# Index staging and gather pacing: one per-group index tile and semaphore in place of two half tiles and a separate wait for buffer reuse

A Trainium2 kernel in raw Bass, reviewed for correctness before it was run.

## The reference

~~~python
import numpy as np
import jax
import jax.numpy as jnp
def _softmax(x, axis=-1):
    return jax.nn.softmax(x, axis=axis)
def _gelu(x):
    return jax.nn.gelu(x, approximate=True)
def _silu(x):
    return jax.nn.silu(x)
def _sigmoid(x):
    return jax.nn.sigmoid(x)
def _layernorm(x, axis=-1, eps=1e-05):
    m = jnp.mean(x, axis=axis, keepdims=True)
    v = jnp.var(x, axis=axis, keepdims=True)
    return (x - m) / jnp.sqrt(v + eps)
def _scatter_add(tgt, idx, src, axis=0):
    return tgt.at[idx].add(src)
def _segment_sum(src, seg, n):
    return jax.ops.segment_sum(src, seg, n)
kernel_name = 'mk_gnn_preln_d1_gnn_r8_cac31f'
def setup_inputs(seed: int=0):
    np.random.seed(seed)
    _w = jnp.asarray
    def _rec_inputs():
        import jax
        import jax.numpy as jnp
        _gk = jax.random.key(seed)
        x = -0.0003713 + 1 * jax.random.normal(jax.random.fold_in(_gk, 1), (6250, 128), jnp.float32)
        _s = jax.random.randint(jax.random.fold_in(_gk, 2), (50000,), 0, 6250, jnp.int32)
        _d = jax.random.randint(jax.random.fold_in(_gk, 3), (50000,), 0, 6250, jnp.int32)
        _loop = jnp.arange(6250, dtype=jnp.int32)
        src = jnp.concatenate([_s, _d, _loop])
        dst = jnp.concatenate([_d, _s, _loop])
        _o = jnp.argsort(dst, stable=True)
        src = src[_o]
        dst = dst[_o]
        edge_type_8 = jax.random.randint(jax.random.fold_in(_gk, 12), (106250,), 0, 8, jnp.int32)
        return (x, src, dst, edge_type_8)
    x, src, dst, edge_type_8 = _rec_inputs()
    def _L0_gnn_setup():
        import jax, jax.numpy as jnp
        import numpy as np
        N_NODES = 12500
        N_EDGES = 75000
        DIM = 128
        NUM_RELS = 8
        key = jax.random.key(seed)
        k_x, k_ei, k_et, k_w, k_root = jax.random.split(key, 5)
        x = jax.random.normal(k_x, (N_NODES, DIM), dtype=jnp.float32)
        edge_index = jax.random.randint(k_ei, (2, N_EDGES), 0, N_NODES, dtype=jnp.int64)
        edge_type = jax.random.randint(k_et, (N_EDGES,), 0, NUM_RELS, dtype=jnp.int64)
        W = jax.random.normal(k_w, (NUM_RELS, DIM, DIM), dtype=jnp.float32) * 0.05
        W_root = jax.random.normal(k_root, (DIM, DIM), dtype=jnp.float32) * 0.05
        bias = jnp.zeros((DIM,), dtype=jnp.float32)
        return {'x': x, 'W': W, 'W_root': W_root, 'bias': bias, 'edge_index': edge_index, 'edge_type': edge_type}
    _L0_gnn_all = _L0_gnn_setup()
    _L0_gnn_in = {k: v for k, v in _L0_gnn_all.items() if k in ('W', 'W_root', 'bias')}
    del _L0_gnn_all
    return {'x': x, 'src': src, 'dst': dst, 'edge_type_8': edge_type_8, 'L0_gnn_W': _L0_gnn_in['W'], 'L0_gnn_W_root': _L0_gnn_in['W_root'], 'L0_gnn_bias': _L0_gnn_in['bias']}
def reference(x, src, dst, edge_type_8, L0_gnn_W, L0_gnn_W_root, L0_gnn_bias):
    import jax
    import jax.numpy as jnp
    def _L0_gnn_ref(x, W, W_root, bias, edge_index, edge_type):
        import jax, jax.numpy as jnp
        import numpy as np
        N_NODES = 12500
        N_EDGES = 75000
        DIM = 128
        NUM_RELS = 8
        src = edge_index[0]
        dst = edge_index[1]
        n = x.shape[0]
        num_rels = W.shape[0]
        x_j = x[src]
        out = x @ W_root + bias
        for r in range(num_rels):
            m = (edge_type == r).astype(x.dtype)
            msg = x_j @ W[r] * m[:, None]
            agg = jax.ops.segment_sum(msg, dst, num_segments=n)
            cnt = jax.ops.segment_sum(m, dst, num_segments=n)
            out = out + agg / jnp.maximum(cnt, 1.0)[:, None]
        return out
    edge_index = jnp.stack([src, dst])
    h = jnp.maximum(_layernorm(x, axis=-1), 0.0)
    x = x + _L0_gnn_ref(h, L0_gnn_W, L0_gnn_W_root, L0_gnn_bias, edge_index, edge_type_8)
    return x
_drawn_inputs = setup_inputs
def setup_inputs(seed=0):
    import zlib
    import numpy as np
    out = dict(_drawn_inputs(seed))
    spreads = {'L0_gnn_bias': (0.0, 0.1)}
    factors = {}
    for name, (base, spread) in spreads.items():
        noise = np.random.default_rng([zlib.crc32(name.encode()), seed]).standard_normal(out[name].shape)
        drawn = base * np.exp(spread * noise) if base else spread * noise
        out[name] = jnp.asarray(drawn.astype(out[name].dtype))
    for name, factor in factors.items():
        out[name] = (out[name] * factor).astype(out[name].dtype)
    return out
~~~

## The kernel before

This version passed the check below.

Parts that the change does not touch are left out, as marked.

~~~python
from contextlib import ExitStack
from math import ceil, floor, sqrt
import numpy as np
import concourse.bass as bass
from concourse import mybir
P = 128
F = 128
R = 8
N = 6250
E = 106250
TILES = ceil(E / P)
GT = 3
GROUPS = 5
IT = GT * GROUPS
BLK = 112
ITERS = ceil(TILES / IT)
BLOCKS = ceil(N / BLK)
LAG = 2
GALL = ceil(TILES / GT)
LASTN = N - (BLOCKS - 1) * BLK
RING = 5
LIVE = 4
SEG = BLK * R
CHUNKS = ceil(TILES / P)
ROWS_L = TILES - (CHUNKS - 1) * P
EDGES_L = E - (TILES - 1) * P
PAD_DST = -1
EPS = 1e-5
NODES_PER_TILE = N * P / E
FLAT = 6.0
def window(j):
    a, b = j * NODES_PER_TILE, (j + 1) * NODES_PER_TILE
    spread = lambda nodes: FLAT * sqrt(nodes * N / E)
    return max(0, floor(a - spread(a))), ceil(b + 1 + spread(b))
WINDOWS = [window(j) for j in range(GT)]
WIN = WINDOWS[-1][1] * R
OHW = max(b - a for a, b in WINDOWS) * R
SPAN = RING * BLK * R
TRASH = BLOCKS * SEG
OWN_AT = 3
INV_STEPS = 5
IDX_A = 8
PARTS = 3
CHECKS = 2 * GT + 4
VW = F + 4
assert 2 * WIN <= 512 and BLOCKS == ITERS and GALL * GT == TILES
def rgcn(nc, x, src, dst, etype, w, w_root, bias, out):
    f32, bf16, i32 = mybir.dt.float32, mybir.dt.bfloat16, mybir.dt.int32
    ALU, ACT, AX = mybir.AluOpType, mybir.ActivationFunctionType, mybir.AxisListType
    sums = nc.dram_tensor("segment_sums", [TRASH + P, VW], f32, kind="Internal").ap()
    with ExitStack() as ctx:
        def sb(name, shape, dt=f32):
            return ctx.enter_context(nc.sbuf_tensor(name, shape, dt))
        def pb(name, shape, dt=f32):
            return ctx.enter_context(nc.psum_tensor(name, shape, dt))
        def sem(name):
            return ctx.enter_context(nc.semaphore(name))
        e_rows_i = sb("e_rows_i", [P, 3, CHUNKS, P], i32)
        e_rows = sb("e_rows", [P, 3, CHUNKS, P])
        src_i = sb("src_i", [P, CHUNKS * P], i32)
        dst_f = sb("dst_f", [P, CHUNKS * P])
        type_f = sb("type_f", [P, CHUNKS * P])
        seg_f = sb("seg_f", [P, CHUNKS * P])
        rel_f = sb("rel_f", [P, GALL * GT])
        base8 = sb("base8", [P, GALL])
        base_i = sb("base_i", [1, GALL], i32)
        idx_a = sb("idx_a", [P, IDX_A], i32)
        idx_b = sb("idx_b", [P, IT - IDX_A], i32)
        xg = sb("xg", [P, IT, F])
        hg = sb("hg", [P, IT, F])
        onehot = sb("onehot", [P, IT, OHW])
        stats = sb("stats", [P, GROUPS, GT + 1, 6])
        mv = sb("mv", [P, GROUPS, GT + 1, 2])
        std = sb("std", [P, GROUPS, GT + 1])
        rstd = sb("rstd", [P, GROUPS, GT + 1])
        nmr = sb("nmr", [P, GROUPS, GT + 1])
        ring = sb("ring", [P, 2, SPAN + WIN])
        means = sb("means", [P, R, BLK])
        x_own = sb("x_own", [P, F])
        h_own = sb("h_own", [P, F])
        hT = sb("hT", [P, BLK])
        cnt_row = sb("cnt_row", [1, SEG])
        inv = sb("inv", [BLK, R])
        rest = sb("rest", [BLK, R])
        inv_parts = sb("inv_parts", [BLK, PARTS, R], bf16)
        invT = sb("invT", [PARTS * R, BLK], bf16)
# ... lines 87 to 98 left out
        eps = sb("eps", [P, 1])
        lin8 = sb("lin8", [P, ITERS * GROUPS])
        dev8 = sb("dev8", [P, GALL])
        ext = sb("ext", [P, CHECKS])
        bad = sb("bad", [P, CHECKS])
        bad1 = sb("bad1", [P, 1])
        flag = sb("flag", [1, 1], i32)
        g_idx = sb("g_idx", [P, 1], i32)
        g_put = sb("g_put", [P, 1], i32)
        g_x = sb("g_x", [P, F])
        g_h = sb("g_h", [P, VW])
# ... lines 110 to 114 left out
        g_col = sb("g_col", [P, 8])
        g_row = sb("g_row", [P, 1])
        g_s = sb("g_s", [P, R, VW])
        g_c = sb("g_c", [P, R])
        acc = pb("acc", [P, GROUPS, 2, 256])
        fin = pb("fin", [P, 2, 512])
        zp = pb("zp", [P, 512])
        finT = fin[:, 0, :].bitcast(bf16)
        src0_in, consts_in = sem("src0_in"), sem("consts_in")
        edges_in = [sem("src_in"), sem("dst_in"), sem("type_in")]
        pads, ident_made, pick_made = sem("pads"), sem("ident_made"), sem("pick_made")
        iota_made, low_made = sem("iota_made"), sem("low_made")
        filled, first_zero = sem("filled"), sem("first_zero")
        table_loaded = sem("table_loaded")
        src0_f, dst_conv, type_conv, srcs_conv = sem("src0_f"), sem("dst_conv"), sem("type_conv"), sem("srcs_conv")
        src0_T, dst_T, type_T, srcs_T, base_T = sem("src0_T"), sem("dst_T"), sem("type_T"), sem("srcs_T"), sem("base_T")
        src0_i, srcs_i, type_sb, dst_sb = sem("src0_i"), sem("srcs_i"), sem("type_sb"), sem("dst_sb")
        seg_ready, base_ready, rel_ready = sem("seg_ready"), sem("base_ready"), sem("rel_ready")
        idxa_ready, idxb_ready = sem("idxa_ready"), sem("idxb_ready")
        gathered = [sem(f"gathered{j}") for j in range(IT)]
        passed = sem("passed")
        stats_done, aggr_done = sem("stats_done"), sem("aggr_done")
        std_ready, rstd_done, norm_ready = sem("std_ready"), sem("rstd_done"), sem("norm_ready")
        h_ready, onehot_ready = sem("h_ready"), sem("onehot_ready")
        group_summed, group_added = sem("group_summed"), sem("group_added")
        own_in, own_h, own_T, own_sb = sem("own_in"), sem("own_h"), sem("own_T"), sem("own_sb")
        fold_done, summed, slot_clear = sem("fold_done"), sem("summed"), sem("slot_clear")
        cnt_sb, cnt_T, inv_step, inv_ready = sem("cnt_sb"), sem("cnt_T"), sem("inv_step"), sem("inv_ready")
        inv_T, inv_sb, inv_spread = sem("inv_T"), sem("inv_sb"), sem("inv_spread")
        means_ready, z_done, y_ready, stored = sem("means_ready"), sem("z_done"), sem("y_ready"), sem("stored")
        check_step, bad_ready, bad_sum, flag_ready = sem("check_step"), sem("bad_ready"), sem("bad_sum"), sem("flag_ready")
        g_added, g_step, g_const = sem("g_added"), sem("g_step"), sem("g_const")
        g_idx_ready, g_gathered, g_var, g_std = sem("g_idx_ready"), sem("g_gathered"), sem("g_var"), sem("g_std")
        g_norm, g_h_ready, g_keys, g_spread = sem("g_norm"), sem("g_h_ready"), sem("g_keys"), sem("g_spread")
        g_eq_ready, g_summed, g_put_ready, g_put_written = (
            sem("g_eq_ready"), sem("g_summed"), sem("g_put_ready"), sem("g_put_written"))
        g_in, g_sums_in, g_means, g_T = sem("g_in"), sem("g_sums_in"), sem("g_means"), sem("g_T")
        g_own_T, g_own_sb, g_means_sb, g_z, g_y, g_stored = (
            sem("g_own_T"), sem("g_own_sb"), sem("g_means_sb"), sem("g_z"), sem("g_y"), sem("g_stored"))
        block = ctx.enter_context(nc.Block())
        def static(i, value=0):
            return isinstance(i, int) and i == value
        def tiles_in(i, q):
            return GT if not isinstance(i, int) else max(0, min(GT, TILES - i * IT - q * GT))
        def block_of(i, lag=LAG):
            return None if isinstance(i, int) and i < lag else i - lag
        def rows_of(b):
            return LASTN if static(b, BLOCKS - 1) else BLK
        def settled(eng):
            eng.sem_inc(passed, 1)
        def run_iterations(eng, iteration):
            for i in range(LAG + 2):
                iteration(i)
            with eng.Fori(LAG + 2, ITERS - 1) as i:
                iteration(i)
            iteration(ITERS - 1)
        acc_flat = acc[:, :, :, :].rearrange("p q a w -> p (q a w)")
        dstT = acc_flat[:, 0:CHUNKS * P]
# ... lines 173 to 177 left out
        def _(sp):
# ... lines 179 to 195 left out
            def store(b, n):
                sp.wait_ge(y_ready, b + 1)
                sp.dma_start(out[bass.ds(b * BLK, n), :], y[0:n, :]).then_inc(stored, 16)
            def load(b, n):
                sp.dma_start(x_own[0:n, :], x[bass.ds(b * BLK, n), :]).then_inc(own_in, 16)
            with sp.Fori(0, BLOCKS - 2) as b:
                store(b, BLK)
# ... lines 203 to 209 left out
            with sp.If(general):
# ... lines 211 to 213 left out
                def block_io(b, n, before):
                    if before is not None:
                        sp.wait_ge(g_stored, before)
                    sp.dma_start(g_s[0:n, :, :], sums[bass.ds(b * SEG, n * R), :]
                                 .rearrange("(n r) c -> n r c", r=R)).then_inc(g_sums_in, 16)
                    sp.dma_start(x_own[0:n, :], x[bass.ds(b * BLK, n), :]).then_inc(g_in, 16)
                    sp.wait_ge(g_y, b + 1)
                    sp.dma_start(out[bass.ds(b * BLK, n), :], y[0:n, :]).then_inc(g_stored, 16)
                block_io(0, BLK, None)
                with sp.Fori(1, BLOCKS - 1) as b:
                    block_io(b, BLK, 16 * b)
                block_io(BLOCKS - 1, LASTN, 16 * (BLOCKS - 1))
                sp.wait_ge(g_stored, 16 * BLOCKS)
                settled(sp)
        @block.gpsimd
        def _(pool):
            for a, v in ((0, 0), (1, PAD_DST), (2, 0)):
                nc.gpsimd.memset(e_rows_i[:, a, CHUNKS - 1, :], v).then_inc(pads, 1)
            nc.gpsimd.memset(ident[:, :], 0.0).then_inc(ident_made, 1)
            pool.wait_ge(ident_made, 1)
            nc.gpsimd.affine_select(out=ident[:, :], in_=ident[:, :], compare_op=ALU.not_equal, fill=1.0,
                                    base=0, pattern=[[-1, P]], channel_multiplier=1).then_inc(ident_made, 1)
            nc.gpsimd.iota(iota[:, :], [[1, WIN]], base=0, channel_multiplier=0,
                           allow_small_or_imprecise_dtypes=True).then_inc(iota_made, 1)
            def gathers(i, n):
                for j in range(n):
                    if j == 0:
                        pool.wait_ge(idxa_ready, i + 1)
                    if j == IDX_A:
                        pool.wait_ge(idxb_ready, i + 1)
                    if j % GT == 0 and not static(i):
                        pool.wait_ge(h_ready, IT * (i - 1) + j + GT)
                    if j % GT == 0 or j == IDX_A:
                        settled(pool)
                    at = idx_a[:, j:j + 1] if j < IDX_A else idx_b[:, j - IDX_A:j - IDX_A + 1]
                    nc.gpsimd.indirect_dma_start(
                        out=xg[:, j, :], out_offset=None, in_=x,
                        in_offset=bass.IndirectOffsetOnAxis(ap=at, axis=0)).then_inc(gathered[j], 16)
                    if static(i) and j == GT - 1:
                        nc.gpsimd.tensor_copy(ident_bf[:, :], ident[:, :]).then_inc(ident_made, 1)
                        nc.gpsimd.memset(pick[:, :, :], 0.0).then_inc(pick_made, 1)
                        for k in range(PARTS):
                            pool.wait_ge(pick_made, k + 1)
                            nc.gpsimd.affine_select(out=pick[:, :, :], in_=pick[:, :, :], compare_op=ALU.not_equal,
                                                    fill=1.0, base=-k * R, pattern=[[-1, R], [0, P]],
                                                    channel_multiplier=1).then_inc(pick_made, 1)
                        nc.gpsimd.iota(lin8[:, :], [[SEG, ITERS], [0, GROUPS]], base=-SEG, channel_multiplier=0,
                                       allow_small_or_imprecise_dtypes=True).then_inc(low_made, 1)
            gathers(0, IT)
            with pool.Fori(1, ITERS - 1) as i:
                gathers(i, IT)
            gathers(ITERS - 1, TILES - (ITERS - 1) * IT)
            pool.wait_ge(flag_ready, 1)
            general = pool.value_load(flag[0:1, 0:1], min_val=0, max_val=1)
            with pool.If(general):
                nc.gpsimd.memset(g_low[:, :], 1.0).then_inc(g_const, 1)
                pool.wait_ge(g_const, 1)
                nc.gpsimd.affine_select(out=g_low[:, :], in_=g_low[:, :], compare_op=ALU.is_gt, fill=0.0,
                                        base=0, pattern=[[-1, P]], channel_multiplier=1).then_inc(g_const, 1)
                nc.gpsimd.iota(g_row[:, :], [[1, 1]], base=TRASH, channel_multiplier=1,
                               allow_small_or_imprecise_dtypes=True).then_inc(g_const, 1)
                with pool.Fori(0, TILES) as t:
                    pool.wait_ge(g_idx_ready, t + 1)
                    settled(pool)
                    nc.gpsimd.indirect_dma_start(
                        out=g_x[:, :], out_offset=None, in_=x,
                        in_offset=bass.IndirectOffsetOnAxis(ap=g_idx[:, :], axis=0)).then_inc(g_gathered, 16)
                    pool.wait_ge(g_put_ready, t + 1)
                    settled(pool)
                    nc.gpsimd.indirect_dma_start(
                        out=sums, out_offset=bass.IndirectOffsetOnAxis(ap=g_put[:, :], axis=0),
                        in_=g_v[:, :], in_offset=None, compute_op=ALU.add).then_inc(g_added, 16)
        @block.scalar
        def _(act):
            flat = lambda v: v.rearrange("p c e -> p (c e)")
            act.wait_ge(filled, 1)
            nc.scalar.activation(std[:, 0, 0:1], eps[:, :], ACT.Sqrt).then_inc(table_loaded, 1)
            act.wait_ge(edges_in[2], 64)
            nc.scalar.activation(flat(e_rows[:, 2, :, :]), flat(e_rows_i[:, 2, :, :]), ACT.Copy).then_inc(type_conv, 1)
            act.wait_ge(type_T, 1)
            nc.scalar.activation(type_f[:, :], typeT, ACT.Copy).then_inc(type_sb, 1)
            act.wait_ge(edges_in[0], 48)
            nc.scalar.activation(flat(e_rows[:, 0, 1:CHUNKS, :]), flat(e_rows_i[:, 0, 1:CHUNKS, :]), ACT.Copy).then_inc(srcs_conv, 1)
            act.wait_ge(srcs_T, 1)
            nc.scalar.activation(src_i[:, P:], srcT, ACT.Copy).then_inc(srcs_i, 1)
            def stage(i, half):
                lo, to, ready = ((0, idx_a, idxa_ready), (IDX_A, idx_b, idxb_ready))[half]
                if static(i, 1):
                    act.wait_ge(src0_i, 1)
                    act.wait_ge(srcs_i, 1)
                nc.scalar.activation(to[:, :], src_i[:, bass.ds(i * IT + lo, to.shape[1])], ACT.Copy).then_inc(ready, 1)
            def deviations(k, q, lo, m):
                act.wait_ge(aggr_done, k + 1)
                nc.scalar.activation(std[:, q, lo:m], mv[:, q, lo:m, 1], ACT.Sqrt, bias=eps[:, :]).then_inc(std_ready, 1)
                act.wait_ge(norm_ready, k + 1)
            def normalise(i, q, n, own):
                g = i * GROUPS + q
                deviations(g if n else GALL, q, 0 if n else GT, GT + own)
                if n and not static(i):
                    act.wait_ge(group_summed, g - GROUPS + 1)
                for j in range(n):
                    t = q * GT + j
                    nc.scalar.activation(hg[:, t, :], xg[:, t, :], ACT.Relu, bias=nmr[:, q, j:j + 1],
                                         scale=rstd[:, q, j:j + 1]).then_inc(h_ready, 1)
            def counts_out(b):
                act.wait_ge(summed, b + 1)
                if not static(b):
                    act.wait_ge(cnt_T, b)
                nc.scalar.activation(cnt_row[:, :], ring[0:1, 1, bass.ds((b % RING) * SEG, SEG)],
                                     ACT.Copy).then_inc(cnt_sb, 1)
            def own(b, q):
                n = rows_of(b)
                if not static(b):
                    act.wait_ge(own_T, b)
                nc.scalar.activation(h_own[0:n, :], x_own[0:n, :], ACT.Relu, bias=nmr[0:n, q, GT:GT + 1],
                                     scale=rstd[0:n, q, GT:GT + 1]).then_inc(own_h, 1)
            def own_copies(b):
                n = rows_of(b)
                act.wait_ge(own_T, b + 1)
                if not static(b):
                    act.wait_ge(z_done, b)
                nc.scalar.activation(hT[:, 0:n], zp[:, 0:n], ACT.Copy).then_inc(own_sb, 1)
                act.wait_ge(inv_T, b + 1)
                if not static(b):
                    act.wait_ge(inv_spread, b)
                nc.scalar.activation(invT[:, :], finT[0:PARTS * R, 0:BLK], ACT.Copy).then_inc(inv_sb, 1)
            def clear_slot(b):
                act.wait_ge(means_ready, b + 1)
                for a in range(2):
                    nc.scalar.activation(ring[:, a, bass.ds((b % RING) * SEG, SEG)], zeros[:, :],
                                         ACT.Copy).then_inc(slot_clear, 1)
            def iteration(i):
                b, done = block_of(i), block_of(i, LAG + 1)
                for q in range(GROUPS):
                    n = tiles_in(i, q)
                    own_here = int(q == OWN_AT and b is not None)
                    if n or own_here:
                        normalise(i, q, n, own_here)
                    if q == 1 and done is not None:
                        clear_slot(done)
                    if q == 1 and b is not None:
                        counts_out(b)
                    if q == 2 and not static(i, ITERS - 1):
                        stage(i + 1, 0)
                    if q == OWN_AT and b is not None:
                        own(b, q)
                    if q == 4 and b is not None:
                        own_copies(b)
                    if q == 4 and not static(i, ITERS - 1):
                        stage(i + 1, 1)
            run_iterations(act, iteration)
            for b in range(BLOCKS - LAG, BLOCKS):
                deviations(GALL + b - BLOCKS + LAG + 1, OWN_AT, GT, GT + 1)
                counts_out(b)
                own(b, OWN_AT)
                own_copies(b)
            act.wait_ge(flag_ready, 1)
            general = act.value_load(flag[0:1, 0:1], min_val=0, max_val=1)
            with act.If(general):
                def h_of(k, src_t, dst_t, n):
                    act.wait_ge(g_var, k + 1)
                    nc.scalar.activation(g_col[0:n, 2:3], g_col[0:n, 1:2], ACT.Sqrt, bias=eps[0:n, :]).then_inc(g_std, 1)
                    act.wait_ge(g_norm, k + 1)
                    nc.scalar.activation(dst_t[0:n, 0:F], src_t[0:n, 0:F], ACT.Relu, bias=g_col[0:n, 4:5],
                                         scale=g_col[0:n, 3:4]).then_inc(g_h_ready, 1)
                with act.Fori(0, TILES) as t:
                    h_of(t, g_x, g_h, P)
                def block_h(b, n):
                    h_of(b + TILES, x_own, h_own, n)
                    act.wait_ge(g_own_T, b + 1)
                    nc.scalar.activation(hT[:, 0:n], zp[:, 0:n], ACT.Copy).then_inc(g_own_sb, 1)
                    act.wait_ge(g_T, b + 1)
                    settled(act)
                    for r in range(R):
                        at = (r % (R // 2)) * BLK
                        nc.scalar.activation(means[:, r, 0:n], fin[:, r // (R // 2), at:at + n], ACT.Copy).then_inc(g_means_sb, 1)
                with act.Fori(0, BLOCKS - 1) as b:
                    block_h(b, BLK)
                block_h(BLOCKS - 1, LASTN)
        @block.vector
        def _(dve):
            nc.vector.memset(eps[:, :], EPS).then_inc(filled, 1)
            nc.vector.memset(zeros[:, :], 0.0).then_inc(filled, 1)
            nc.vector.memset(first[:, :], 0.0).then_inc(first_zero, 1)
            dve.wait_ge(src0_in, 16)
            nc.vector.tensor_copy(e_rows[:, 0, 0, :], e_rows_i[:, 0, 0, :]).then_inc(src0_f, 1)
            nc.vector.memset(ones[:, :], 1.0).then_inc(filled, 1)
            nc.vector.memset(ones_bf[:, :], 1.0).then_inc(filled, 1)
            dve.wait_ge(first_zero, 1)
            nc.vector.memset(first[0:1, :], 1.0).then_inc(filled, 1)
            dve.wait_ge(src0_T, 1)
            nc.vector.tensor_copy(idx_a[:, :], zp[:, 0:IDX_A]).then_inc(idxa_ready, 1)
            nc.vector.tensor_copy(idx_b[:, :], zp[:, IDX_A:IT]).then_inc(idxb_ready, 1)
            nc.vector.tensor_copy(src_i[:, 0:P], zp[:, 0:P]).then_inc(src0_i, 1)
            dve.wait_ge(edges_in[1], 64)
            nc.vector.tensor_copy(e_rows[:, 1, :, :], e_rows_i[:, 1, :, :]).then_inc(dst_conv, 1)
            nc.vector.memset(ring[:, :, :], 0.0).then_inc(filled, 1)
            nc.vector.memset(mv[:, :, :, :], 1.0).then_inc(filled, 1)
            dve.wait_ge(dst_T, 1)
            nc.vector.tensor_copy(dst_f[:, :], dstT).then_inc(dst_sb, 1)
            dve.wait_ge(base_T, 1)
            nc.vector.tensor_scalar(base8[:, :], baseT, float(R), None, ALU.mult).then_inc(base_ready, 1)
            nc.vector.tensor_copy(base_i[:, :], baseT[0:1, :]).then_inc(base_ready, 1)
            dve.wait_ge(type_sb, 1)
            nc.vector.scalar_tensor_tensor(out=seg_f[:, :], in0=dstT, scalar=float(R), in1=type_f[:, :],
                                           op0=ALU.mult, op1=ALU.add).then_inc(seg_ready, 1)
            dve.wait_ge(base_ready, 2)
            dve.wait_ge(seg_ready, 1)
            rels = rel_f[:, :].rearrange("p (g j) -> p g j", j=GT)
            nc.vector.tensor_tensor(rels, seg_f[:, 0:TILES].rearrange("p (g j) -> p g j", j=GT),
                                    base8[:, :].unsqueeze(2).to_broadcast([P, GALL, GT]),
# ... lines 425 to 428 left out
            def onehots_and_stats(i, q, n, between):
                g = i * GROUPS + q
                if not static(i):
                    dve.wait_ge(group_summed, g - GROUPS + 1)
                for j in range(n):
                    t = q * GT + j
# ... lines 435 to 437 left out
                    nc.vector.tensor_scalar(onehot[:, t, 0:(e - a) * R], iota[:, a * R:e * R],
                                            rel_f[:, bass.ds(i * IT + t, 1)], None,
                                            ALU.is_equal).then_inc(onehot_ready, 1)
                    dve.wait_ge(gathered[t], 16 * (i + 1))
                    nc.vector.bn_stats(stats[:, q, j, :], xg[:, t, :]).then_inc(stats_done, 1)
            def own_stats(b, q):
# ... lines 444 to 446 left out
            def aggregate(q, n, own, total):
                dve.wait_ge(stats_done, total)
                settled(dve)
                parts = [(j, P) for j in range(n)] + ([(GT, own)] if own else [])
                for j, p in parts:
                    last = nc.vector.bn_aggr(mv[0:p, q, j, :], stats[0:p, q, j, :])
                last.then_inc(aggr_done, 1)
            def scales(k, q, lo, m):
                dve.wait_ge(std_ready, k + 1)
                nc.vector.reciprocal(rstd[:, q, lo:m], std[:, q, lo:m]).then_inc(rstd_done, 1)
                dve.wait_ge(rstd_done, k + 1)
                nc.vector.scalar_tensor_tensor(out=nmr[:, q, lo:m], in0=mv[:, q, lo:m, 0], scalar=-1.0,
                                               in1=rstd[:, q, lo:m], op0=ALU.mult, op1=ALU.mult).then_inc(norm_ready, 1)
            def segment_of(g):
                return (dve.value_load(base_i[0:1, bass.ds(g, 1)], min_val=0, max_val=N - 1) % (RING * BLK)) * R
            def add_group(g, start, q, n, cleared):
                width = WINDOWS[n - 1][1] * R
                at = bass.ds(start, width)
                if cleared is not None:
                    dve.wait_ge(slot_clear, cleared)
                if not static(g):
                    dve.wait_ge(group_added, g)
                dve.wait_ge(group_summed, g + 1)
                nc.vector.tensor_tensor(ring[:, :, at], ring[:, :, at], acc[:, q, :, 0:width],
                                        ALU.add).then_inc(group_added, 1)
            def finish_sums(b, groups):
# ... lines 473 to 487 left out
            def inverse_counts(b):
                dve.wait_ge(cnt_T, b + 1)
                if not static(b):
                    dve.wait_ge(inv_T, b)
                nc.vector.tensor_scalar(inv[:, :], fin[0:BLK, 0, 0:R], 1.0, None, ALU.max).then_inc(inv_step, 1)
# ... lines 493 to 507 left out
            def mean_sums(b):
                dve.wait_ge(inv_spread, b + 1)
                if not static(b):
                    dve.wait_ge(z_done, b)
                nc.vector.tensor_tensor(
                    means[:, :, :].rearrange("p (a r) n -> p a r n", a=2),
                    ring[:, 0, bass.ds((b % RING) * SEG, SEG)].rearrange("p (n a r) -> p a r n", r=R // 2, a=2),
                    fin[:, :, 0:SEG // 2].rearrange("p a (r n) -> p a r n", r=R // 2),
                    ALU.mult).then_inc(means_ready, 1)
            def finish_output(b):
                n = rows_of(b)
                dve.wait_ge(z_done, b + 1)
                if not static(b):
                    dve.wait_ge(stored, 16 * b)
                nc.vector.tensor_tensor(y[0:n, :], zp[0:n, 0:F], x_own[0:n, :], ALU.add).then_inc(y_ready, 1)
            def iteration(i):
                b, done = block_of(i), block_of(i, LAG + 1)
                for q in range(GROUPS):
                    n = tiles_in(i, q)
                    g = i * GROUPS + q
                    own = BLK if q == OWN_AT and b is not None else 0
                    adds = not (isinstance(g, int) and (g < 2 or g - 2 >= GALL))
                    start = segment_of(g - 2) if adds else None
                    between = inverse_parts(b) if q == 3 and b is not None else []
                    if n:
                        onehots_and_stats(i, q, n, between)
                    if own:
                        own_stats(b, q)
                    if n or own:
                        owns = 0 if b is None else (b + 1 if q >= OWN_AT else b)
                        tiles = min(TILES, i * IT + q * GT + n) if isinstance(i, int) else i * IT + q * GT + n
                        aggregate(q, n, own, tiles + owns)
                    for step in between:
                        step()
                    if q == 0 and done is not None:
                        mean_sums(done)
                    if q == 1 and done is not None:
                        finish_output(done)
                    if adds:
                        at = (i - 1, q + 3) if q < 2 else (i, q - 2)
                        add_group(g - 2, start, at[1], tiles_in(*at), 2 * (done + 1) if q == 2 and done is not None else None)
                    if q == 1 and b is not None:
                        finish_sums(b, i * GROUPS)
                    if q == 2 and b is not None:
                        inverse_counts(b)
                    if n or own:
                        scales(g if n else GALL, q, 0 if n else GT, GT + (1 if own else 0))
            def check_order():
                cols = []
                def extreme(values, p, op, limit, neutral=None):
# ... lines 558 to 563 left out
                    steps[0] += 1
                    cols.append((limit, ALU.is_gt if op == ALU.max else ALU.is_lt))
                steps = [0]
                dve.wait_ge(low_made, 1)
# ... lines 568 to 587 left out
                dve.wait_ge(bad_sum, 1)
                nc.vector.tensor_scalar(flag[:, :], zp[0:1, 0:1], 1.0, None, ALU.min).then_inc(flag_ready, 1)
            iteration(0)
            check_order()
            for i in range(1, LAG + 2):
                iteration(i)
            with dve.Fori(LAG + 2, ITERS - 1) as i:
                iteration(i)
            iteration(ITERS - 1)
            mean_sums(BLOCKS - LAG - 1)
            finish_output(BLOCKS - LAG - 1)
# ... lines 599 to 611 left out
            with dve.If(general):
# ... lines 613 to 627 left out
                TILE_STEPS = 7
                with dve.Fori(0, TILES) as t:
                    s0 = 2 + t * TILE_STEPS
                    dve.wait_ge(g_added, 16 * (t + 1))
                    settled(dve)
                    nc.vector.tensor_copy(g_idx[:, :], src_i[:, bass.ds(t, 1)]).then_inc(g_idx_ready, 1)
                    key = seg_f[:, bass.ds(t, 1)]
                    nc.vector.tensor_scalar(g_key[:, :], ones[:, :], key, None, ALU.mult).then_inc(g_keys, 1)
                    dve.wait_ge(g_spread, t + 1)
# ... lines 637 to 653 left out
                def block_means(b, n, first_step):
# ... lines 655 to 665 left out
                    settled(dve)
                    nc.vector.tensor_tensor(y[0:n, :], zp[0:n, 0:F], x_own[0:n, :], ALU.add).then_inc(g_y, 1)
                done = 2 + TILES * TILE_STEPS
                with dve.Fori(0, BLOCKS - 1) as b:
# ... lines 670 to 672 left out
        def _(pe):
            pe.wait_ge(ident_made, 2)
            pe.wait_ge(src0_f, 1)
            nc.tensor.transpose(zp[:, 0:P], e_rows[:, 0, 0, :], ident[:, :]).then_inc(src0_T, 1)
            def transposes(to, a, c0, done):
                for c in range(c0, CHUNKS):
                    last = nc.tensor.transpose(to[:, (c - c0) * P:(c - c0 + 1) * P], e_rows[:, a, c, :], ident[:, :])
                last.then_inc(done, 1)
            pe.wait_ge(dst_conv, 1)
# ... lines 682 to 692 left out
            def sums_of(i, q, n):
                g = i * GROUPS + q
                if not static(i):
                    pe.wait_ge(group_added, g - GROUPS + 1)
                for j in range(n):
                    t = q * GT + j
                    a, e = WINDOWS[j]
                    at, width = slice(a * R, e * R), (e - a) * R
                    pe.wait_ge(h_ready, i * IT + t + 1)
                    pe.wait_ge(onehot_ready, i * IT + t + 1)
                    nc.tensor.matmul(acc[:, q, 0, at], hg[:, t, :], onehot[:, t, 0:width],
                                     start=(j == 0), stop=(j == n - 1), skip_group_check=True)
                    halves = onehot[:, t, 0:width].bitcast(bf16).rearrange("p (w h) -> p w h", h=2)[:, :, 1]
                    last = nc.tensor.matmul(acc[:, q, 1, at], ones_bf[:, :], halves,
                                            start=False, stop=(j == n - 1), skip_group_check=True)
                last.then_inc(group_summed, 1)
# ... lines 709 to 717 left out
            def own_transposes(b):
                n = rows_of(b)
                pe.wait_ge(own_h, b + 1)
                if not static(b):
                    pe.wait_ge(y_ready, b)
                nc.tensor.transpose(zp[:, 0:n], h_own[0:n, :], ident[0:n, 0:n]).then_inc(own_T, 1)
                pe.wait_ge(inv_ready, b + 1)
                nc.tensor.transpose(finT[0:PARTS * R, 0:BLK], inv_parts[:, :, :].rearrange("n k r -> n (k r)"),
# ... lines 726 to 758 left out
            pe.wait_ge(bad_ready, 1)
            nc.tensor.matmul(zp[0:1, 0:1], bad1[:, :], ones[:, 0:1], start=True, stop=True).then_inc(bad_sum, 1)
            pe.wait_ge(srcs_i, 1)
            pe.wait_ge(flag_ready, 1)
# ... lines 763 to 777 left out
            with pe.If(general):
# ... lines 779 to 784 left out
                def block_out(b, n):
                    pe.wait_ge(g_h_ready, b + TILES + 1)
                    nc.tensor.transpose(zp[:, 0:n], h_own[0:n, :], ident[0:n, 0:n]).then_inc(g_own_T, 1)
                    pe.wait_ge(g_means, b + 1)
                    for r in range(R):
# ... lines 790 to 798 left out
_INS = ["x", "src", "dst", "edge_type_8", "L0_gnn_W", "L0_gnn_W_root", "L0_gnn_bias"]
def kernel(**inputs):
# ... lines 801 to 804 left out
    for name in _INS:
        a = np.ascontiguousarray(inputs[name])
        arrays[f"in_{name}"] = a
        args.append(nc.dram_tensor(f"in_{name}", a.shape, mybir.dt.from_np(a.dtype), kind="ExternalInput").ap())
    out = nc.dram_tensor("out_0", (N, F), mybir.dt.float32, kind="ExternalOutput").ap()
# ... lines 810 to 813 left out
~~~

## The change

The change merges `idx_a` and `idx_b` into one tile `idx` and stages the source indices group by group, right after ScalarE has normalised the same group of the previous iteration. GpSimd then needs one wait per group: `idx_ready` says both that the indices are there and that the `xg` slots of that group are free, because ScalarE does the staging after the reads of `xg`. This drops the wait on `h_ready` and lets the gathers of the next iteration start as early as each group allows.

~~~diff
--- before.py
+++ after.py
@@ -38,9 +38,8 @@
 SPAN = RING * BLK * R
 TRASH = BLOCKS * SEG
 OWN_AT = 3
 INV_STEPS = 5
-IDX_A = 8
 PARTS = 3
 CHECKS = 2 * GT + 4
 VW = F + 4
 assert 2 * WIN <= 512 and BLOCKS == ITERS and GALL * GT == TILES
@@ -63,10 +62,9 @@
         seg_f = sb("seg_f", [P, CHUNKS * P])
         rel_f = sb("rel_f", [P, GALL * GT])
         base8 = sb("base8", [P, GALL])
         base_i = sb("base_i", [1, GALL], i32)
-        idx_a = sb("idx_a", [P, IDX_A], i32)
-        idx_b = sb("idx_b", [P, IT - IDX_A], i32)
+        idx = sb("idx", [P, IT], i32)
         xg = sb("xg", [P, IT, F])
         hg = sb("hg", [P, IT, F])
         onehot = sb("onehot", [P, IT, OHW])
         stats = sb("stats", [P, GROUPS, GT + 1, 6])
@@ -129,9 +127,9 @@
         src0_f, dst_conv, type_conv, srcs_conv = sem("src0_f"), sem("dst_conv"), sem("type_conv"), sem("srcs_conv")
         src0_T, dst_T, type_T, srcs_T, base_T = sem("src0_T"), sem("dst_T"), sem("type_T"), sem("srcs_T"), sem("base_T")
         src0_i, srcs_i, type_sb, dst_sb = sem("src0_i"), sem("srcs_i"), sem("type_sb"), sem("dst_sb")
         seg_ready, base_ready, rel_ready = sem("seg_ready"), sem("base_ready"), sem("rel_ready")
-        idxa_ready, idxb_ready = sem("idxa_ready"), sem("idxb_ready")
+        idx_ready = sem("idx_ready")
         gathered = [sem(f"gathered{j}") for j in range(IT)]
         passed = sem("passed")
         stats_done, aggr_done = sem("stats_done"), sem("aggr_done")
         std_ready, rstd_done, norm_ready = sem("std_ready"), sem("rstd_done"), sem("norm_ready")
@@ -236,20 +234,14 @@
             nc.gpsimd.iota(iota[:, :], [[1, WIN]], base=0, channel_multiplier=0,
                            allow_small_or_imprecise_dtypes=True).then_inc(iota_made, 1)
             def gathers(i, n):
                 for j in range(n):
-                    if j == 0:
-                        pool.wait_ge(idxa_ready, i + 1)
-                    if j == IDX_A:
-                        pool.wait_ge(idxb_ready, i + 1)
-                    if j % GT == 0 and not static(i):
-                        pool.wait_ge(h_ready, IT * (i - 1) + j + GT)
-                    if j % GT == 0 or j == IDX_A:
+                    if j % GT == 0:
+                        pool.wait_ge(idx_ready, i * GROUPS + j // GT + 1)
                         settled(pool)
-                    at = idx_a[:, j:j + 1] if j < IDX_A else idx_b[:, j - IDX_A:j - IDX_A + 1]
                     nc.gpsimd.indirect_dma_start(
                         out=xg[:, j, :], out_offset=None, in_=x,
-                        in_offset=bass.IndirectOffsetOnAxis(ap=at, axis=0)).then_inc(gathered[j], 16)
+                        in_offset=bass.IndirectOffsetOnAxis(ap=idx[:, j:j + 1], axis=0)).then_inc(gathered[j], 16)
                     if static(i) and j == GT - 1:
                         nc.gpsimd.tensor_copy(ident_bf[:, :], ident[:, :]).then_inc(ident_made, 1)
                         nc.gpsimd.memset(pick[:, :, :], 0.0).then_inc(pick_made, 1)
                         for k in range(PARTS):
@@ -295,14 +287,14 @@
             act.wait_ge(edges_in[0], 48)
             nc.scalar.activation(flat(e_rows[:, 0, 1:CHUNKS, :]), flat(e_rows_i[:, 0, 1:CHUNKS, :]), ACT.Copy).then_inc(srcs_conv, 1)
             act.wait_ge(srcs_T, 1)
             nc.scalar.activation(src_i[:, P:], srcT, ACT.Copy).then_inc(srcs_i, 1)
-            def stage(i, half):
-                lo, to, ready = ((0, idx_a, idxa_ready), (IDX_A, idx_b, idxb_ready))[half]
-                if static(i, 1):
+            def stage(i, q):
+                if static(i, 1) and q == 0:
                     act.wait_ge(src0_i, 1)
                     act.wait_ge(srcs_i, 1)
-                nc.scalar.activation(to[:, :], src_i[:, bass.ds(i * IT + lo, to.shape[1])], ACT.Copy).then_inc(ready, 1)
+                nc.scalar.activation(idx[:, q * GT:(q + 1) * GT], src_i[:, bass.ds(i * IT + q * GT, GT)],
+                                     ACT.Copy).then_inc(idx_ready, 1)
             def deviations(k, q, lo, m):
                 act.wait_ge(aggr_done, k + 1)
                 nc.scalar.activation(std[:, q, lo:m], mv[:, q, lo:m, 1], ACT.Sqrt, bias=eps[:, :]).then_inc(std_ready, 1)
                 act.wait_ge(norm_ready, k + 1)
@@ -348,20 +340,18 @@
                     n = tiles_in(i, q)
                     own_here = int(q == OWN_AT and b is not None)
                     if n or own_here:
                         normalise(i, q, n, own_here)
+                    if not static(i, ITERS - 1) and tiles_in(i + 1, q):
+                        stage(i + 1, q)
                     if q == 1 and done is not None:
                         clear_slot(done)
                     if q == 1 and b is not None:
                         counts_out(b)
-                    if q == 2 and not static(i, ITERS - 1):
-                        stage(i + 1, 0)
                     if q == OWN_AT and b is not None:
                         own(b, q)
                     if q == 4 and b is not None:
                         own_copies(b)
-                    if q == 4 and not static(i, ITERS - 1):
-                        stage(i + 1, 1)
             run_iterations(act, iteration)
             for b in range(BLOCKS - LAG, BLOCKS):
                 deviations(GALL + b - BLOCKS + LAG + 1, OWN_AT, GT, GT + 1)
                 counts_out(b)
@@ -401,10 +391,9 @@
             nc.vector.memset(ones_bf[:, :], 1.0).then_inc(filled, 1)
             dve.wait_ge(first_zero, 1)
             nc.vector.memset(first[0:1, :], 1.0).then_inc(filled, 1)
             dve.wait_ge(src0_T, 1)
-            nc.vector.tensor_copy(idx_a[:, :], zp[:, 0:IDX_A]).then_inc(idxa_ready, 1)
-            nc.vector.tensor_copy(idx_b[:, :], zp[:, IDX_A:IT]).then_inc(idxb_ready, 1)
+            nc.vector.tensor_copy(idx[:, :], zp[:, 0:IT]).then_inc(idx_ready, GROUPS)
             nc.vector.tensor_copy(src_i[:, 0:P], zp[:, 0:P]).then_inc(src0_i, 1)
             dve.wait_ge(edges_in[1], 64)
             nc.vector.tensor_copy(e_rows[:, 1, :, :], e_rows_i[:, 1, :, :]).then_inc(dst_conv, 1)
             nc.vector.memset(ring[:, :, :], 0.0).then_inc(filled, 1)
~~~

## The check

The check is the build for the chip, then a run in the instruction-level simulator with its race detector on. The run must end, and the outputs must be finite and agree with the reference within bounds. The ways it can end:

A. it passes
B. a data race: two accesses to the same memory (SBUF, PSUM or DRAM) that nothing orders, a PSUM bank conflict among them
C. a semaphore race: a wait that different increments can meet, or an increment or clear that is not ordered with a wait and can change what the wait sees
D. deadlock or hang: instructions wait on each other for ever, whether the build finds the cycle, the simulator stops, or the run times out
E. NaN or inf turns up in an output or on the way
F. wrong values: finite, but they differ from the reference by more than the check allows
G. a read of memory that was never written or still holds another tile's data, or an access out of bounds
H. the build refuses the kernel: no space, an operand or instruction that the hardware rules do not allow, or a check of the builder such as low-precision accumulation
I. the chip stops the program with an error

## The review, before the run

Sizes: TILES = 831, IT = 15, GROUPS = 5, ITERS = 56, CHUNKS * P = 896. The last iteration has 831 - 825 = 6 tiles, which is two groups.

**Reuse of `xg` (least trusted place).** The old gather waited on `h_ready`; that line is gone. The slots of group q are read by `bn_stats` on VectorE and by the Relu activations on ScalarE.
- Both must finish before gather (i+1, q). That gather now waits only for `idx_ready` from `stage(i + 1, q)`.
- `stage(i + 1, q)` follows `normalise(i, q, ...)` in ScalarE's program. ScalarE's queue is strict FIFO (the Trainium skill, "TensorE: Matmul & The Clock Gate"), so the increment at stage completion comes after the Relu reads.
- The passing version already uses a later increment to cover earlier work on one engine. In `aggregate`, only the last `bn_aggr` carries `aggr_done`; in `transposes`, only the last transpose carries `done`.
- The `bn_stats` reads are ordered by `stats_done`, then `aggr_done`, then the wait in `deviations`. This closes the suspicion unless the detector models ScalarE differently.

**Reuse of `idx`.** Stage (i+1, q) overwrites three columns that gather (i, q) read.
- The gather's completion is awaited by `dve.wait_ge(gathered[t], 16 * (i + 1))` for every tile of the group. `aggr_done` follows, and ScalarE waits for it before the Relu and the stage.
- Other groups' gathers may be in flight at that moment, but they read other columns, so the bytes are disjoint. `xg`, `mv` and `stats` are sliced by group in the same way.

**Counts.** The first copy raises `idx_ready` by 5. Stage (i, q) for i ≥ 1 is ScalarE increment 5(i-1)+q+1, which gives 5i+q+1.
- The wait is `i * GROUPS + j // GT + 1`, the same number.
- Iteration 0 waits for 1 to 5, all met by the single +5. Iteration 1 waits for 6 to 10.
- The last waits are 276 and 277. The loop trip i = 54 stages all five groups of 55, so the final value is 280 and nothing starves.

**Two engines on one semaphore.** VectorE adds 5, and ScalarE adds 1 per group afterwards. Stage (1, 0) waits for `src0_i`, whose copy comes after the `idx` copy on VectorE. The increments are therefore ordered, as they were for `idxa_ready`. Later groups of iteration 1 need no second wait, since ScalarE has already passed it.

**The increment of 5.** `then_inc(idx_ready, GROUPS)` is the only visible compute increment other than 1. The Trainium skill's overview page, "Trainium Kernel Development and Optimization", lists compute semaphores as incrementing by 1. A builder that enforced this would refuse the kernel. The call takes a general count, and the wait before it is for another semaphore, so refusal looks unlikely but is not excluded by the code shown.

**Deadlock.** Gather (i+1, q) needs normalise (i, q), which needs gather (i, q), which was issued earlier in GpSimd's program. The new stage adds no wait except `src0_i` and `srcs_i` at i = 0, and both are produced before the iterations. `clear_slot`, `counts_out` and `own_copies` come after the stage within the same q, so they cannot delay that group's indices.

**Bounds and initial data.**
- The largest slice is 55 * 15 + 12 + 3 = 840, within 896.
- `pads` fills the last chunk of `e_rows_i`, so columns 831 to 839 are written.
- The first copy fills all 15 columns of `idx` from `zp[:, 0:IT]`.

**Other checks found safe.**
- `tiles_in(i + 1, q)` returns GT for a loop variable and is nonzero for static i from 0 to 3.
- Indices below 6250 survive the fp32 conversion exactly.
- The tile takes 60 bytes per partition, the same total as before, and one semaphore is saved.
- `settled(pool)` still follows the wait of every group.
- ScalarE gains three dynamic slices per iteration; VectorE already has more than fifteen.
- No arithmetic changes.

Chances: A 77%, B 7%, C 4%, D 3%, E 1%, F 1%, G 1%, H 5%, I 1%.

Forecast: A

## The result

The version passed the check.

## Why

**Free `xg` slots.** The old gather waited on `h_ready`. The new one has only `pool.wait_ge(idx_ready, i * GROUPS + j // GT + 1)`. For gather (i+1, q), the increment that meets it comes from `stage(i + 1, q)`. ScalarE issues that after `normalise(i, q, n, own_here)`, whose three Relu activations read the slots.

Those reads finish before the later activation raises `idx_ready`, because ScalarE's queue is in order. The passing earlier version has the same shape on TensorE: only the last matmul of a group carries `group_summed`, and `hg` and `onehot` are reused on that count. The race detector accepted it here on ScalarE.

The `bn_stats` reads come earlier still. `dve.wait_ge(stats_done, total)` precedes the `bn_aggr` that raises `aggr_done`, and ScalarE waits for that in `deviations`.

Placing the stage call before `normalise` would break this: a gather could then write `xg` while the Relus still read it (not run).

**Reuse of `idx`.** Stage (i+1, q) overwrites the columns that gathers (i, q) use as offsets. `dve.wait_ge(gathered[t], 16 * (i + 1))` covers all three tiles before their statistics, hence before `aggr_done` and the stage. Gathers of other groups may be in flight, but they read other columns. Writing all 15 columns after group 0 could overwrite offsets of gathers not yet finished or issued (not run).

**Counts.** The first copy adds 5. Stage (i, q) then brings the value to 5i + q + 1, exactly the wait. The last iteration, i = 55, has six tiles and waits for 276 and 277. In trip 54 of the hardware loop `tiles_in(i + 1, q)` returns GT for every q, so the final value is 280.

The initial 5 matters. With an increment of 1, the total would be 1 + 275 = 276. The copy would meet the wait for 1, and the later stages would meet every wait from 2 to 276. The wait for 277 would never be met, since ScalarE stages nothing in the last iteration, so the run would hang (not run).

**Two writers of one semaphore.** VectorE's +5 and ScalarE's +1 cannot swap. `stage(1, 0)` waits for `src0_i`, raised after the `idx` copy on VectorE. It also follows `normalise(0, 0)`, which needs gathers that themselves waited for that +5.

**No cycle.** `normalise(i, q)` needs gathers (i, q), which GpSimd issues earlier than gathers (i+1, q). The stage sits ahead of `clear_slot`, `counts_out`, `own` and `own_copies`, so their waits do not hold back that group's indices.

**Bounds.** The highest column read from `src_i` is 839 of 896, and columns from 831 on come from the memset in `pads`.

**Not settled.** The pass shows that the build and the simulator accept a compute increment of 5. It does not show whether the gathers start earlier or the kernel is faster, since no timing appears.

## On a chip

The Trainium skill's overview page, "Trainium Kernel Development and Optimization", gives 1 as the compute semaphore increment, so the single increment of `GROUPS` (5) on the `idx` copy is untested on silicon here. The `xg` reuse rests on the statement in "TensorE: Matmul & The Clock Gate" that ScalarE's queue is strict FIFO; that the earlier reads are over when the later activation signals is inferred from it, and no chip run is shown.

## The review in hindsight

The forecast was right. The deciding step was to treat the deleted `h_ready` wait as a dependency that needed a new carrier, and to find it: "`stage(i + 1, q)` follows `normalise(i, q, ...)` in ScalarE's program." The separate argument for `idx` through `gathered[t]` and the count of 280 against 277 closed the next two places.

Two supports could have been stronger. For one increment covering earlier work, the review cited `aggr_done` and the transposes' `done`. The closer precedent is `group_summed` on the last matmul, which already licenses overwriting `hg` and `onehot` after earlier reads on that engine.

For the two writers of `idx_ready` it leaned on `src0_i` alone. The chain through gathers (0, 0) and `aggr_done` orders them as well, so the argument survives without that wait. Neither point changes the conclusion.

The 5% on a build refusal was a fair reserve for the increment of 5, which the result settled for the build and the simulator only.

## What to carry to other kernels

When a change drops a buffer-reuse wait and lets another semaphore carry it, name every reader of the buffer and show that each finishes before the increment that now frees it. On one in-order engine, the place of the signalling instruction after the reads is then part of the correctness, so moving it is not a free choice. When one semaphore counts an initial bulk fill and later per-group steps, write out the value at the first, second and last trip, including a short last iteration, and check that increments from different engines cannot swap.
